# A change to a kernel

A Trainium2 kernel in Tile for eight cores. Each change is traced through the code before it is run; then its result is given, and at the end why.

## The inputs

From the reference program:

~~~python
kernel_name = 'mk_xattn_ffn_d1_seqx_r4_d6382c'
~~~

The reference program's inputs, by name, type and shape, before any split over the cores:

~~~text
x: bfloat16 [64, 128, 256]
ctx_1024: bfloat16 [64, 128, 256]
L0_xattn_Wq: bfloat16 [256, 16]
L0_xattn_bq: bfloat16 [16]
L0_xattn_Wout: bfloat16 [256, 256]
L0_xattn_bout: bfloat16 [256]
L0_ffn_w_gate: bfloat16 [704, 256]
L0_ffn_w_up: bfloat16 [704, 256]
L0_ffn_w_down: bfloat16 [256, 704]
~~~

## The kernel

This version passes the check below.

~~~python
import math
from contextlib import ExitStack
import ml_dtypes
import numpy as np
import concourse.bass as bass
import concourse.tile as tile
from concourse import mybir
from concourse.libnrt import PhysicalAddress, get_dma_mask_from_physical, logical_to_physical_core_id
BF = mybir.dt.bfloat16
F16 = mybir.dt.float16
F32 = mybir.dt.float32
U16 = mybir.dt.uint16
ALU = mybir.AluOpType
ACTF = mybir.ActivationFunctionType
AX = mybir.AxisListType
SHARD = ("core_a", "core_b", "hbm")
GROUPS = [list(range(8))]
K_TOP = int(2 * np.log(512))
NEG = -3.0e38
FLOOR = 16384.0 * 1e-12
MAGIC = 1.5 * 2.0**32
def input_shard_spec():
    return {
        "x": (SHARD, None, None),
        "ctx_1024": (SHARD, None, None),
        "L0_ffn_w_down": (SHARD, None),
    }
def _tables():
    n = 128
    m = np.arange(n)
    freq = np.concatenate([np.arange(65), np.arange(1, 64)])
    is_sin = np.arange(n) >= 65
    ang = 2 * np.pi * np.outer(freq, m) / n
    cosm, sinm = np.cos(ang), np.sin(ang)
    H = np.where(is_sin[:, None], sinm, cosm)
    S = np.zeros((n, n))
    for f in range(1, 64):
        S[f, 64 + f] = 1
        S[64 + f, f] = 1
    g = np.where((freq == 0) | (freq == 64), 1.0, 2.0)[:, None] / n
    sgn = np.where(is_sin, 1.0, -1.0)[:, None]
    noedge = ((freq != 0) & (freq != 64))[:, None]
    M1 = g * cosm / 1024.0
    M2 = sgn * g * sinm / 1024.0 * noedge
    C1 = cosm
    C2 = -sgn * sinm * noedge
    Minv = g * H
    bf = np.concatenate([S.T, Minv.T, np.eye(n)], axis=1).astype(ml_dtypes.bfloat16)
    f32 = np.concatenate([M1, M2, C1, C2], axis=1).astype(np.float32)
    sel = np.zeros((128, 8, 128))
    for b in range(8):
        for k in range(128):
            sel[64 + b * 8 + k % 8, b, k] = 1
    sel = sel.astype(ml_dtypes.bfloat16)
    selt = np.ascontiguousarray(sel[64:].transpose(2, 1, 0))
    sel = sel.reshape(128, 1024)
    return np.ascontiguousarray(H.T).astype(ml_dtypes.bfloat16), bf, f32, sel, selt
def kernel(tc, ins, outs):
    nc = tc.nc
    out = outs[0]
    x, ctx = ins["x"], ins["ctx_1024"]
    ht_np, bf_np, f32_np, sel_np, selt_np = _tables()
    ht_dram = nc.inline_tensor(ht_np, name="tab_ht")
    bf_dram = nc.inline_tensor(bf_np, name="tab_bf")
    f32_dram = nc.inline_tensor(f32_np, name="tab_f32")
    sel_dram = nc.inline_tensor(sel_np, name="tab_sel")
    selt_dram = nc.inline_tensor(selt_np, name="tab_selt")
    ET = mybir.EngineType
    with (
        tc.sbuf_pool(name="cst", bufs=1) as cst,
        tc.sbuf_pool(name="wk", bufs=2) as wk,
        tc.sbuf_pool(name="sm", bufs=2) as sm,
        tc.psum_pool(name="px", bufs=2) as px,
        tc.psum_pool(name="pt", bufs=2) as pt,
        ExitStack() as tail,
    ):
        xt = cst.tile([128, 8, 256], BF, name="xt")
        ct = cst.tile([128, 8, 256], BF, name="ct")
        HT = cst.tile([128, 128], BF, name="HT")
        tb = cst.tile([128, 384], BF, name="tb")
        tf = cst.tile([128, 512], F32, name="tf")
        wq = cst.tile([128, 2, 16], BF, name="wq")
        wo = cst.tile([128, 2, 256], BF, name="wo")
        bq = cst.tile([1, 16], BF, name="bq")
        bo = cst.tile([1, 256], BF, name="bo")
        wraw = cst.tile([128, 704], BF, name="wraw")
        sel = cst.tile([128, 1024], BF, name="sel")
        hqa = cst.tile([128, 8, 768], BF, name="hqa")
        xr = x.rearrange("b m d -> m b d")
        cr = ctx.rearrange("b m d -> m b d")
        nc.sync.dma_start(xt[:, 0:2, :], xr[:, 0:2, :])
        nc.sync.dma_start(xt[:, 2:5, :], xr[:, 2:5, :])
        nc.scalar.dma_start(HT[:], ht_dram[:])
        nc.sync.dma_start(xt[:, 5:8, :], xr[:, 5:8, :])
        nc.scalar.dma_start(ct[:, 0:4, :], cr[:, 0:4, :])
        nc.sync.dma_start(ct[:, 4:8, :], cr[:, 4:8, :])
        nc.sync.dma_start(wq[:], ins["L0_xattn_Wq"].rearrange("(c k) h -> k c h", c=2))
        nc.sync.dma_start(bq[:], ins["L0_xattn_bq"].rearrange("(o h) -> o h", o=1))
        nc.sync.dma_start(tb[:], bf_dram[:])
        pid = nc.sync.partition_id()
        for name, off in (("L0_ffn_w_gate", 0), ("L0_ffn_w_up", 256)):
            wv = ins[name].rearrange("(b j) k -> j b k", j=16)
            for jj in range(2):
                nc.sync.dma_start(
                    wraw[jj * 44 : (jj + 1) * 44, off : off + 256],
                    wv[bass.ds(pid * 2 + jj, 1), :, :].rearrange("j b k -> (j b) k"),
                )
        nc.sync.dma_start(wraw[96:128, :], ins["L0_ffn_w_down"][:, :])
        nc.sync.dma_start(tf[:], f32_dram[:])
        nc.sync.dma_start(wo[:], ins["L0_xattn_Wout"].rearrange("(p l) c -> l p c", p=2))
        nc.sync.dma_start(bo[:], ins["L0_xattn_bout"].rearrange("(o h) -> o h", o=1))
        nc.sync.dma_start(sel[:], sel_dram[:])
        nc.sync.dma_start(hqa[:, :, 704:768], selt_dram[:])
        ST, MINVT, ID = (tb[:, k * 128 : (k + 1) * 128] for k in range(3))
        M1, M2, C1, C2 = (tf[:, k * 128 : (k + 1) * 128] for k in range(4))
        stack = ExitStack()
        pa = stack.enter_context(tc.psum_pool(name="pa", bufs=4))
        stack.enter_context(tc.manual_schedule(engines={ET.PE, ET.Activation, ET.DVE, ET.Pool}))
        avg = cst.tile([128, 128], BF, name="avg")
        nc.vector.memset(avg[:], 1.0 / 256.0)
        hot = cst.tile([128, 512], BF, name="hot")
        nc.vector.memset(hot[:], 0.0)
        epsc = cst.tile([128, 1], F32, name="epsc")
        nc.vector.memset(epsc[:], 1e-5)
        warm = cst.tile([1, 4], F32, name="warm")
        nc.scalar.activation(out=warm[:, 0:1], in_=epsc[0:1, :], func=ACTF.Sqrt)
        ones = cst.tile([8, 128], F32, name="ones")
        nc.vector.memset(ones[:], 1.0)
        onesb = cst.tile([1, 128], BF, name="onesb")
        nc.vector.memset(onesb[:], 0.0)
        nc.vector.memset(onesb[:, 64:128], 1.0)
        e0 = cst.tile([1, 128], BF, name="e0")
        nc.vector.memset(e0[:], 0.0)
        nc.vector.memset(e0[:, 0:1], 128.0)
        half = cst.tile([128, 2, 2], F32, name="half")
        nc.gpsimd.memset(half[:, 0, :], 0.5)
        nc.gpsimd.memset(half[:, 1, :], -0.5)
        wl = cst.tile([128, 16, 44], BF, name="wl")
        nc.gpsimd.memset(wl[:], 0.0)
        wqn = cst.tile([128, 768], BF, name="wqn")
        nc.gpsimd.memset(wqn[:, 704:768], 0.0)
        def warmup(ps, n):
            for _ in range(n):
                nc.tensor.matmul(ps, lhsT=avg[:], rhs=hot[:, 0 : ps.shape[1]], start=True, stop=True, skip_group_check=True)
        w0 = px.tile([128, 512], F32, tag="x1", name="w0")
        warmup(w0[:], 7)
        st = cst.tile([128, 8, 6], F32, name="st")
        mv = cst.tile([128, 8, 2], F32, name="mv")
        sd = cst.tile([128, 8], F32, name="sd")
        rs = cst.tile([128, 8], F32, name="rs")
        hts = cst.tile([128, 8, 128], BF, name="hts")
        wqc = cst.tile([128, 2, 16], BF, name="wqc")
        cf = cst.tile([128, 2, 8, 128], BF, name="cf")
        xf = cst.tile([128, 2, 8, 128], BF, name="xf")
        P = {}
        def bn1(b):
            nc.vector.bn_stats(out=st[:, b, :], in_=xt[:, b, :])
        def ag1(b):
            nc.vector.bn_aggr(out=mv[:, b, :], in_=st[:, b, :])
        def sqrt1(q):
            bs = slice(q * 4, q * 4 + 4)
            nc.scalar.activation(out=sd[:, bs], in_=mv[:, bs, 1], func=ACTF.Sqrt, bias=epsc[:], scale=1.0)
        def rec1(q):
            bs = slice(q * 4, q * 4 + 4)
            nc.vector.reciprocal(out=rs[:, bs], in_=sd[:, bs])
        def hts1(b):
            nc.vector.tensor_scalar(out=hts[:, b, :], in0=HT[:], scalar1=rs[:, b : b + 1], scalar2=None, op0=ALU.mult)
        def dft(key, src, q, rhs):
            ps = [pa.tile([128, 512], F32, tag="d", name="dps") for kc in range(2)]
            for i in range(4):
                for kc in range(2):
                    nc.tensor.matmul(
                        ps[kc][:, i * 128 : (i + 1) * 128],
                        lhsT=src[:, q * 4 + i, kc * 128 : (kc + 1) * 128],
                        rhs=rhs(q * 4 + i),
                        start=True,
                        stop=True,
                    )
            P[key, q] = ps
        def dev(key, dst, q, kc, eng):
            o = dst[:, kc, q * 4 : (q + 1) * 4, :].rearrange("p b r -> p (b r)")
            (nc.scalar.copy if eng is nc.scalar else nc.vector.tensor_copy)(out=o, in_=P[key, q][kc][:])
        def project(src, w, dst):
            nc.tensor.matmul(
                dst, lhsT=e0[:], rhs=bq[:, None, :].to_broadcast([1, 8, 16]),
                start=True, stop=False, skip_group_check=True,
            )
            for b in range(8):
                for kc in range(2):
                    nc.tensor.matmul(
                        dst[:, b * 16 : (b + 1) * 16], lhsT=src[:, kc, b, :], rhs=w[:, kc, :],
                        start=False, stop=(kc == 1 and b == 7), skip_group_check=True,
                    )
        bn1(0)
        bn1(1)
        ag1(0)
        bn1(2)
        ag1(1)
        bn1(3)
        ag1(2)
        ag1(3)
        dft("c", ct, 0, lambda b: HT[:])
        sqrt1(0)
        dev("c", cf, 0, 0, nc.scalar)
        dev("c", cf, 0, 1, nc.scalar)
        dft("c", ct, 1, lambda b: HT[:])
        mps = pt.tile([128, 512], F32, tag="pt", name="mps")
        for kc in range(2):
            nc.tensor.matmul(mps[:, 0:16], lhsT=avg[:], rhs=wq[:, kc, :], start=(kc == 0), stop=(kc == 1))
        warmup(w0[:], 2)
        bn1(4)
        bn1(5)
        ag1(4)
        bn1(6)
        ag1(5)
        bn1(7)
        ag1(6)
        ag1(7)
        sqrt1(1)
        dev("c", cf, 1, 0, nc.scalar)
        dev("c", cf, 1, 1, nc.scalar)
        rec1(0)
        for b in range(4):
            hts1(b)
        rec1(1)
        for b in range(4, 8):
            hts1(b)
        dft("x", xt, 0, lambda b: hts[:, b, :])
        nc.vector.tensor_tensor(
            out=wqc[:], in0=wq[:], in1=mps[:, None, 0:16].to_broadcast([128, 2, 16]), op=ALU.subtract
        )
        dft("x", xt, 1, lambda b: hts[:, b, :])
        bps = px.tile([128, 512], F32, tag="x1", name="bps")
        project(cf, wq, bps[:, 0:128])
        warmup(w0[:], 1)
        dev("x", xf, 0, 1, nc.vector)
        dev("x", xf, 0, 0, nc.scalar)
        bsb = cst.tile([128, 128], BF, name="bsb")
        nc.scalar.copy(out=bsb[:].rearrange("r (p b) -> r p b", p=2), in_=bps[:, 0:128].rearrange("r (b p) -> r p b", p=2))
        b2ps = pt.tile([128, 512], F32, tag="pt", name="b2ps")
        nc.tensor.matmul(b2ps[:, 0:128], lhsT=ST, rhs=bsb[:], start=True, stop=True)
        dev("x", xf, 1, 1, nc.vector)
        dev("x", xf, 1, 0, nc.scalar)
        b2sb = cst.tile([128, 128], BF, name="b2sb")
        nc.scalar.copy(out=b2sb[:], in_=b2ps[:, 0:128])
        warmup(w0[:], 1)
        aps = px.tile([128, 512], F32, tag="x1", name="aps")
        project(xf, wqc, aps[:, 0:128])
        for k in range(2):
            nc.gpsimd.tensor_copy(
                out=wl[0:88, :, k * 16 : (k + 1) * 16],
                in_=wraw[0:88, k * 256 : (k + 1) * 256].rearrange("p (b j) -> p j b", j=16),
            )
        nc.gpsimd.tensor_copy(out=wl[96:128, :, :], in_=wraw[96:128, :].rearrange("p (b j) -> p j b", j=16))
        wa = cst.tile([128, 44], BF, name="wa")
        ws = cst.tile([128, 44], BF, name="ws")
        wr = cst.tile([128, 44], BF, name="wr")
        wt = cst.tile([128, 704], F16, name="wt")
        wtv = wt[:].rearrange("p (j b) -> p j b", b=44)
        wqv = wqn[:, 0:704].rearrange("p (j b) -> p j b", b=44)
        nc.vector.tensor_reduce(
            out=wa[:], in_=wl[:].rearrange("p j b -> p b j"), axis=AX.X, op=ALU.max, apply_absolute_value=True
        )
        nc.vector.tensor_scalar(
            out=ws[:], in0=wa[:], scalar1=16384.0 / 6.0, scalar2=16384.0 * 1e-12, op0=ALU.mult, op1=ALU.max
        )
        T = cst.tile([128, 2], F32, name="T")
        junk = cst.tile([128, 2, 128], F32, name="junk")
        for k, bb in enumerate((bsb, b2sb)):
            nc.vector.tensor_tensor_reduce(
                out=junk[:, k, :].rearrange("r (p b) -> r p b", p=2),
                in0=aps[:, 0:128].rearrange("r (b p) -> r p b", p=2),
                in1=bb[:].rearrange("r (p b) -> r p b", p=2), scale=1.0, scalar=0.0,
                op0=ALU.mult, op1=ALU.add, accum_out=T[:, k : k + 1],
            )
        cps = pt.tile([128, 512], F32, tag="pt", name="cps")
        w1 = pa.tile([128, 512], F32, tag="d", name="w1")
        warmup(w1[:], 1)
        nc.tensor.matmul(cps[0:1, 0:128], lhsT=T[:, 0:1], rhs=M1, start=True, stop=False)
        nc.tensor.matmul(cps[0:1, 0:128], lhsT=T[:, 1:2], rhs=M2, start=False, stop=True)
        with nc.allow_low_precision(reason="bf16 block scale"):
            nc.vector.reciprocal(out=wr[:], in_=ws[:])
        crow = cst.tile([1, 128], F32, name="crow")
        nc.vector.tensor_copy(out=crow[:], in_=cps[0:1, 0:128])
        call = cst.tile([8, 128], F32, name="call")
        with tc.collective(replica_groups=GROUPS, shared_outs=[call[:]], sems=1) as cc:
            inc = cc.remote_dma_broadcast_einops(call[:], crow[:], remote_sem=cc.sems[0], repeat="R p c -> S (R p) c")
            cc.wait_inc(cc.sems[0], inc, acquire=[call[:]])
        nps = [pa.tile([128, 512], F32, tag="d", name="nps") for p in range(2)]
        nx = cst.tile([128, 2, 257], BF, name="nx")
        nsum = cst.tile([128, 2], F32, name="nsum")
        bx = cst.tile([1, 257], BF, name="bx")
        bsum = cst.tile([1, 1], F32, name="bsum")
        for p in range(2):
            nc.tensor.matmul(nps[p][:, 0:256], lhsT=MINVT, rhs=wo[:, p, :], start=True, stop=True)
        nc.scalar.activation(out=warm[:, 1:2], in_=epsc[0:1, :], func=ACTF.Exp)
        for p in range(2):
            nc.scalar.activation(
                out=nx[:, p, 0:256], in_=nps[p][:, 0:256], func=ACTF.Copy, accum_out=nsum[:, p : p + 1]
            )
        nc.scalar.activation(out=bx[:, 0:256], in_=bo[:], func=ACTF.Copy, accum_out=bsum[:])
        nc.gpsimd.tensor_scalar(out=nx[:, :, 256], in0=nsum[:], scalar1=-1.0 / 256.0, scalar2=None, op0=ALU.mult)
        nc.gpsimd.tensor_scalar(out=bx[:, 256:257], in0=bsum[:], scalar1=-1.0 / 256.0, scalar2=None, op0=ALU.mult)
        nc.vector.tensor_tensor(
            out=wtv, in0=wl[:], in1=wr[:, None, :].to_broadcast([128, 16, 44]), op=ALU.mult
        )
        wtu = wt[:].bitcast(U16)
        nc.vector.tensor_scalar(out=wtu, in0=wtu, scalar1=255.0, scalar2=None, op0=ALU.add)
        nc.vector.tensor_scalar(out=wtu, in0=wtu, scalar1=0xFE00, scalar2=None, op0=ALU.bitwise_and)
        nc.vector.tensor_tensor(
            out=wqv, in0=wtv, in1=ws[:, None, :].to_broadcast([128, 16, 44]), op=ALU.mult
        )
        wtmp = cst.tile([128, 4, 128], BF, name="wtmp")
        for k in range(2):
            nc.gpsimd.tensor_copy(
                out=wtmp[0:88, k * 2 : (k + 1) * 2, :].rearrange("p c q -> p (c q)").rearrange("p (j b) -> p j b", b=16),
                in_=wqv[0:88, :, k * 16 : (k + 1) * 16],
            )
        warmup(w1[:], 4)
        sps = pt.tile([128, 512], F32, tag="pt", name="sps")
        cs = sps[:, 0:128]
        nc.tensor.matmul(cs, lhsT=ones[:], rhs=call[:], start=True, stop=True)
        warmup(w1[:], 3)
        wtp = pa.tile([128, 1024], BF, tag="d", name="wtp")
        for k in range(4):
            nc.tensor.transpose(wtp[:, k * 88 : (k + 1) * 88], wtmp[0:88, k, :], ID[0:88, 0:88])
        for ic in range(6):
            nc.tensor.transpose(
                wtp[:, 352 + ic * 32 : 352 + (ic + 1) * 32],
                wqn[96:128, ic * 128 : (ic + 1) * 128],
                ID[96:128, 96:128],
            )
        m8 = cst.tile([128, 16], F32, name="m8")
        c2 = cst.tile([128, 128], F32, name="c2")
        c3 = cst.tile([128, 128], F32, name="c3")
        nmx = cst.tile([128, 1], F32, name="nmx")
        ex = cst.tile([128, 3, 128], F32, name="ex")
        es = cst.tile([128, 4], F32, name="es")
        jk = cst.tile([128, 3, 128], F32, name="jk")
        nc.vector.max(out=m8[:, 0:8], in_=cs)
        nc.vector.tensor_scalar(out=nmx[:], in0=m8[:, 0:1], scalar1=-1.0, scalar2=None, op0=ALU.mult)
        nc.vector.match_replace(out=c2[:], in_to_replace=m8[:, 0:8], in_values=cs, imm_value=NEG)
        nc.scalar.activation(out=ex[:, 0, :], in_=cs, func=ACTF.Exp, bias=nmx[:], scale=1.0)
        nc.scalar.activation(out=warm[:, 2:3], in_=epsc[0:1, :], func=ACTF.Silu)
        nc.vector.max(out=m8[:, 8:16], in_=c2[:])
        nc.vector.memset(m8[:, K_TOP:16], NEG)
        nc.gpsimd.tensor_tensor(out=ex[:, 1, :], in0=ex[:, 0, :], in1=C1, op=ALU.mult)
        nc.gpsimd.tensor_tensor(out=ex[:, 2, :], in0=ex[:, 0, :], in1=C2, op=ALU.mult)
        nc.vector.match_replace(out=c3[:], in_to_replace=m8[:, 8:16], in_values=c2[:], imm_value=NEG)
        def top(k):
            nc.vector.scalar_tensor_tensor(
                out=jk[:, k, :], in0=c3[:], scalar=-1.0e38, in1=ex[:, k, :], op0=ALU.is_le, op1=ALU.mult,
                accum_out=es[:, k : k + 1],
            )
        uu = cst.tile([128, 2, 2, 128], BF, name="uu")
        nc.gpsimd.memset(uu[:, :, :, 0:64], 0.0)
        def mix(k):
            nc.vector.tensor_scalar(
                out=uu[:, k, :, 64:128], in0=(bsb, b2sb)[k][:].rearrange("r (p b) -> r p b", p=2),
                scalar1=es[:, k + 1 : k + 2], scalar2=es[:, 3:4], op0=ALU.mult, op1=ALU.mult,
            )
        xc = cst.tile([128, 8, 256], BF, name="xc")
        def xc1(b):
            nc.vector.tensor_scalar(
                out=xc[:, b, :], in0=xt[:, b, :], scalar1=mv[:, b, 0:1], scalar2=None, op0=ALU.subtract
            )
        wsh = cst.tile([128, 544], BF, name="wsh")
        nc.scalar.copy(out=wsh[:], in_=wtp[:, 0:544])
        wall = cst.tile([128, 8, 544], BF, name="wall")
        with tc.collective(replica_groups=GROUPS, shared_outs=[wall[:]], sems=1, stream="w") as cc:
            inc = cc.remote_dma_broadcast_einops(wall[:], wsh[:], remote_sem=cc.sems[0], repeat="R p f -> S p R f")
            cc.wait_inc(cc.sems[0], inc, acquire=[wall[:]])
        top(0)
        top(1)
        nc.vector.reciprocal(out=es[:, 3:4], in_=es[:, 0:1])
        top(2)
        mix(0)
        mix(1)
        xc1(0)
        ap_ = pt.tile([128, 512], F32, tag="pt", name="ap_")
        warmup(w1[:], 5)
        mp_ = pa.tile([128, 512], F32, tag="d", name="mp_")
        def amm(dst, c0, c1, k):
            for p in range(2):
                nc.tensor.matmul(
                    dst, lhsT=uu[:, k, p, :], rhs=nx[:, p, c0:c1],
                    start=False, stop=(k == 1 and p == 1), skip_group_check=True,
                )
        nc.tensor.matmul(
            ap_[:, 0:256], lhsT=onesb[:], rhs=bx[:, 0:256], start=True, stop=False, skip_group_check=True
        )
        nc.tensor.matmul(
            mp_[:, 0:1], lhsT=onesb[:], rhs=bx[:, 256:257], start=True, stop=False, skip_group_check=True
        )
        amm(mp_[:, 0:1], 256, 257, 0)
        amm(ap_[:, 0:256], 0, 256, 0)
        amm(mp_[:, 0:1], 256, 257, 1)
        amm(ap_[:, 0:256], 0, 256, 1)
        na = cst.tile([128, 1], F32, name="na")
        nc.vector.tensor_copy(out=na[:], in_=mp_[:, 0:1])
        Ac = cst.tile([128, 256], BF, name="Ac")
        nc.scalar.activation(
            out=Ac[:], in_=ap_[:, 0:256], func=ACTF.Identity, bias=na[:], scale=1.0
        )
        xc1(1)
        xc1(2)
        A = cst.tile([128, 256], BF, name="A")
        nc.vector.tensor_copy(out=A[64:128, :], in_=ap_[64:128, 0:256])
        nc.gpsimd.tensor_copy(out=wall[64:128, :, 512:544], in_=A[64:128, :].rearrange("p (r c) -> p r c", r=8))
        stack.close()
        pgu = tail.enter_context(tc.psum_pool(name="pgu", bufs=2))
        UNITS = ((0,), (1, 2), (3, 4), (5, 6), (7,))
        NU = len(UNITS)
        osb = [cst.tile([128, 256], BF, name=f"osb{b}") for b in range(8)]
        recv = [cst.tile([128, 7, 256], BF, name=f"recv{b}") for b in range(8)]
        V = {}
        def on(fn):
            def run(t, *a):
                if 0 <= t < NU:
                    fn(t, len(UNITS[t]), *a)
            return run
        def identity(ps, src, t, n, stop):
            b0 = UNITS[t][0]
            nc.tensor.matmul(
                ps, lhsT=ID, rhs=src[:, b0 : b0 + n, :].rearrange("p b d -> p (b d)"),
                start=True, stop=stop, skip_group_check=True,
            )
        @on
        def x1mm(t, n):
            x1 = px.tile([128, 512], F32, tag="x1", name="x1")
            identity(x1[:, 0 : n * 256], xc, t, n, False)
            for k, b in enumerate(UNITS[t]):
                nc.tensor.matmul(
                    x1[:, k * 256 : (k + 1) * 256],
                    lhsT=sel[:, b * 128 : (b + 1) * 128],
                    rhs=Ac[:],
                    start=False, stop=(k == n - 1), skip_group_check=True,
                )
            V["x1", t] = x1
        @on
        def bn(t, n):
            ss = sm.tile([128, n], F32, tag="ss", name="ss")
            for k in range(n):
                sj = wk.tile([128, 256], BF, tag="sj", name="sj")
                nc.scalar.activation(
                    out=sj[:], in_=V["x1", t][:, k * 256 : (k + 1) * 256], func=ACTF.Square, accum_out=ss[:, k : k + 1]
                )
            V["ss", t] = ss
        def raw(t):
            return t < 1
        @on
        def rstd(t, n):
            c = FLOOR**2 if raw(t) else 1.0
            ve = sm.tile([128, n], F32, tag="ve", name="ve")
            nc.gpsimd.tensor_scalar(
                out=ve[:], in0=V["ss", t][:], scalar1=c / 256.0, scalar2=c * 1e-5, op0=ALU.mult, op1=ALU.add
            )
            rs2 = sm.tile([128, n], F32, tag="rs2", name="rs2")
            nc.gpsimd.tensor_tensor(out=rs2[:], in0=ve[:], in1=half[:, 0 if raw(t) else 1, 0:n], op=ALU.pow)
            V["rs", t] = rs2
        @on
        def rg(t, n):
            ri = sm.tile([128, n], F32, tag="ri", name="ri")
            nc.vector.reciprocal(out=ri[:], in_=V["rs", t][:])
            rgt = sm.tile([128, n], F32, tag="rg", name="rgt")
            nc.gpsimd.tensor_scalar(out=rgt[:], in0=ri[:], scalar1=FLOOR, scalar2=None, op0=ALU.mult)
            V["rg", t] = rgt
        @on
        def xq(t, n):
            q = wk.tile([128, n, 256], BF, tag="xq", name="xq")
            for k in range(n):
                nc.scalar.activation(
                    out=q[:, k, :].rearrange("p (j b) -> p j b", b=16),
                    in_=V["x1", t][:, k * 256 : (k + 1) * 256].rearrange("p (b j) -> p j b", j=16),
                    func=ACTF.Copy, scale=1.0 if raw(t) else V["rs", t][:, k : k + 1],
                )
            V["x", t] = q
        def q_red(key, t, n, nb, k0, k1):
            if k0 == 0:
                V[key + "a", t] = sm.tile([128, n, nb], BF, tag=key + "a", name="av")
            nc.vector.tensor_reduce(
                out=V[key + "a", t][:, k0:k1, :],
                in_=V[key, t][:, k0:k1, :].rearrange("p t (j b) -> p t b j", b=nb),
                axis=AX.X, op=ALU.max, apply_absolute_value=True,
            )
        def q_s(key, t, n, nb, k0=0, k1=None):
            k1 = n if k1 is None else k1
            if k0 == 0:
                V[key + "s", t] = sm.tile([128, n, nb], BF, tag=key + "s", name="s")
            nc.vector.tensor_scalar(
                out=V[key + "s", t][:, k0:k1, :], in0=V[key + "a", t][:, k0:k1, :], scalar1=16384.0 / 6.0,
                scalar2=FLOOR, op0=ALU.mult, op1=ALU.max,
            )
        def q_r(key, t, n, nb, k0=0, k1=None):
            k1 = n if k1 is None else k1
            if k0 == 0:
                V[key + "r", t] = sm.tile([128, n, nb], BF, tag=key + "r", name="r")
                V[key + "t", t] = wk.tile([128, n, 16 * nb], F16, tag=key + "t", name="tt")
            with nc.allow_low_precision(reason="bf16 block scale"):
                nc.vector.reciprocal(out=V[key + "r", t][:, k0:k1, :], in_=V[key + "s", t][:, k0:k1, :])
        def q_t(key, t, k, nb, eng):
            eng.tensor_tensor(
                out=V[key + "t", t][:, k, :].rearrange("p (j b) -> p j b", b=nb),
                in0=V[key, t][:, k, :].rearrange("p (j b) -> p j b", b=nb),
                in1=V[key + "r", t][:, k, None, :].to_broadcast([128, 16, nb]),
                op=ALU.mult,
            )
        def q_m(key, t, k0=0, k1=None):
            tu = V[key + "t", t][:, k0:k1, :].bitcast(U16)
            nc.vector.tensor_scalar(out=tu, in0=tu, scalar1=MAGIC, scalar2=-MAGIC, op0=ALU.add, op1=ALU.add)
        def q_o(key, t, k, nb, dst, eng):
            eng.tensor_tensor(
                out=dst.rearrange("p (j b) -> p j b", b=nb),
                in0=V[key + "t", t][:, k, :].rearrange("p (j b) -> p j b", b=nb),
                in1=V[key + "s", t][:, k, None, :].to_broadcast([128, 16, nb]),
                op=ALU.mult,
            )
        xred = on(lambda t, n: q_red("x", t, n, 16, 0, n))
        @on
        def xs(t, n):
            if not raw(t):
                q_s("x", t, n, 16)
                return
            s = sm.tile([128, n, 16], BF, tag="xs", name="s")
            for k in range(n):
                nc.vector.tensor_scalar(
                    out=s[:, k, :], in0=V["xa", t][:, k, :], scalar1=16384.0 / 6.0,
                    scalar2=V["rs", t][:, k : k + 1], op0=ALU.mult, op1=ALU.max,
                )
            V["xs", t] = s
        xr = on(lambda t, n: q_r("x", t, n, 16))
        xmag = on(lambda t, n: q_m("x", t))
        hred = on(lambda t, n, k: q_red("h", t, n, 44, k, k + 1) if k < n else None)
        hs = on(lambda t, n, *k: q_s("h", t, n, 44, *k))
        hr = on(lambda t, n, *k: q_r("h", t, n, 44, *k))
        hmag = on(lambda t, n, *k: q_m("h", t, *k))
        @on
        def xt_(t, n, eng):
            for k in range(n):
                q_t("x", t, k, 16, eng)
        @on
        def xo(t, n, eng):
            xqq = wk.tile([128, n, 256], BF, tag="xqq", name="xqq")
            for k in range(n):
                q_o("x", t, k, 16, xqq[:, k, :], eng)
            V["xqq", t] = xqq
        @on
        def xtr(t, n):
            xtp = pt.tile([128, 1024], BF, tag="pt", name="xtp")
            for k in range(n):
                for kc in range(2):
                    s = k * 2 + kc
                    nc.tensor.transpose(xtp[:, s * 128 : (s + 1) * 128], V["xqq", t][:, k, kc * 128 : (kc + 1) * 128], ID)
            V["xtp", t] = xtp
        @on
        def xqT(t, n):
            q = wk.tile([128, n * 2, 128], BF, tag="xqT", name="xqT")
            nc.vector.tensor_copy(out=q[:].rearrange("p s q -> p (s q)"), in_=V["xtp", t][:, 0 : n * 256])
            V["xT", t] = q
            V["h", t] = wk.tile([128, n, 704], BF, tag="h", name="h")
        @on
        def gmm(t, n, c):
            if c >= 2 * n:
                return
            k, hf = divmod(c, 2)
            gu = pgu.tile([128, 2, 512], F32, tag="gu", name="gu")
            for w in range(2):
                for kc in range(2):
                    nc.tensor.matmul(
                        gu[:, w, 0:352],
                        lhsT=V["xT", t][:, k * 2 + kc, :],
                        rhs=wall[:, hf * 4 : (hf + 1) * 4, (w * 2 + kc) * 88 : (w * 2 + kc + 1) * 88],
                        start=(kc == 0),
                        stop=(kc == 1),
                    )
            V["gu", t, c] = gu
            V["last"] = gu
        @on
        def gact(t, n, c):
            if c >= 2 * n:
                return
            gu = V["gu", t, c]
            sc = V["rg", t][:, c // 2 : c // 2 + 1] if raw(t) else 1.0
            sg = wk.tile([128, 352], BF, tag="sg", bufs=4, name="sg")
            nc.scalar.activation(out=sg[:], in_=gu[:, 0, 0:352], func=ACTF.Silu, scale=sc)
            yv = wk.tile([128, 352], BF, tag="yv", bufs=4, name="yv")
            nc.scalar.activation(out=yv[:], in_=gu[:, 1, 0:352], func=ACTF.Copy, scale=sc)
            V["sg", t, c] = sg, yv
        @on
        def gmul(t, n, c, eng):
            if c >= 2 * n:
                return
            k, hf = divmod(c, 2)
            sg, yv = V["sg", t, c]
            eng.tensor_tensor(out=V["h", t][:, k, hf * 352 : (hf + 1) * 352], in0=sg[:], in1=yv[:], op=ALU.mult)
        @on
        def ht(t, n, k):
            if k < n:
                q_t("h", t, k, 44, nc.vector)
        @on
        def ho(t, n, k):
            if k < n:
                q_o("h", t, k, 44, hqa[:, UNITS[t][k], 0:704], nc.vector)
        @on
        def ho_part(t, n, j0, j1):
            c0, c1 = j0 * 44, j1 * 44
            nc.vector.tensor_tensor(
                out=hqa[:, UNITS[t][0], c0:c1].rearrange("p (j b) -> p j b", b=44),
                in0=V["ht", t][:, 0, c0:c1].rearrange("p (j b) -> p j b", b=44),
                in1=V["hs", t][:, 0, None, :].to_broadcast([128, j1 - j0, 44]),
                op=ALU.mult,
            )
        @on
        def ymm(t, n):
            ys = []
            if t < 2:
                y = px.tile([128, 512], F32, tag="x1", name="y")
                ys = [y[:, k * 256 : (k + 1) * 256] for k in range(n)]
            for k, b in enumerate(UNITS[t]):
                if t == 3:
                    y = pgu.tile([128, 2, 512], F32, tag="gu", name="y")
                    ys.append(y[:, 0, 0:256])
                elif t >= 2:
                    y = px.tile([128, 512], F32, tag="x1", name="y")
                    ys.append(y[:, 0:256])
                nc.tensor.matmul(ys[k], lhsT=ID, rhs=xt[:, b, :], start=(k == 0 or t >= 2), stop=False, skip_group_check=True)
            V["y", t] = ys
        @on
        def htr(t, n, k, c0=0, c1=6):
            if k >= n:
                return
            htp = pt.tile([128, 1024], BF, tag="pt", name="htp")
            for ic in range(c0, c1):
                nc.tensor.transpose(
                    htp[:, (ic - c0) * 128 : (ic - c0 + 1) * 128], hqa[:, UNITS[t][k], ic * 128 : (ic + 1) * 128], ID
                )
            V["htp", t, k, c0] = htp
        @on
        def hTe(t, n, k, c0=0, c1=6, eng=None):
            if k >= n:
                return
            if c0 == 0 and c1 == 6:
                V["hT", t, k] = wk.tile([128, 6, 128], BF, tag="hT", name="hT")
            (nc.vector.tensor_copy if eng is nc.vector else nc.scalar.copy)(
                out=V["hT", t, k][:, c0:c1, :].rearrange("p s q -> p (s q)"),
                in_=V["htp", t, k, c0][:, 0 : (c1 - c0) * 128],
            )
        @on
        def down(t, n, k, c0=0, c1=6):
            if k >= n:
                return
            for ic in range(c0, c1):
                nc.tensor.matmul(
                    V["y", t][k],
                    lhsT=V["hT", t, k][:, ic, :],
                    rhs=wall[:, :, 352 + ic * 32 : 352 + (ic + 1) * 32],
                    start=False,
                    stop=(ic == c1 - 1),
                    skip_group_check=True,
                )
        @on
        def oev(t, n, k):
            if k < n:
                nc.scalar.copy(out=osb[UNITS[t][k]][:], in_=V["y", t][k])
        def keep(n):
            warmup(V["last"][:, 0, 352:512], n)
        ov = out.rearrange("(r g) m d -> g m r d", r=8)
        def send(cc, *bs):
            for arm in tc.SwitchCoreId([mybir.EngineType.Pool, mybir.EngineType.SP], n=256):
                rank = arm.logical % 8
                root = arm.logical - rank
                phys = [logical_to_physical_core_id(root + q, arm.node_id_4, trn_type="TRN2") for q in range(8)]
                pa_ = PhysicalAddress.from_phys(phys[0], node_id=arm.node_id_4)
                masks = [get_dma_mask_from_physical(p, phys[0]) for p in phys]
                if rank == 0 and bs[0] == 0:
                    cc.wait_entry_barrier(synchronizes=[r[:] for r in recv])
                for i, b in enumerate(bs):
                    if rank == 0:
                        nc.sync.dma_start(ov[b][:, 0, :], osb[b][:])
                        inc = sum(bin(m).count("1") for m in masks[1:])
                        cc.wait_inc(cc.sems[b], inc, acquire=[recv[b][:]])
                        nc.sync.dma_start(ov[b][:, 1:8, :], recv[b][:])
                    else:
                        cc.remote_dma(
                            recv[b][:, rank - 1],
                            osb[b][:],
                            remote_sem=cc.sems[b],
                            pid=pa_.pnc,
                            routing_id=pa_.rid,
                            dma_engine_mask=masks[rank],
                            **({"local_sem": cc.sems[8 + i]} if bs[0] == 5 else {}),
                        )
                if bs[0] == 5 and rank:
                    for i, b in enumerate(bs):
                        cc.wait_inc(
                            cc.sems[8 + i], bin(masks[rank]).count("1"), acquire_for_writing=[osb[b][:]],
                            block_collective=True,
                        )
        ve_, gp_ = nc.vector, nc.gpsimd
        with (
            tc.collective(replica_groups=GROUPS, shared_outs=[r[:] for r in recv], sems=11, stream="o") as cc,
            tc.manual_schedule(engines={ET.PE, ET.Activation, ET.DVE, ET.Pool, ET.SP}),
        ):
            dm = pgu.tile([128, 2, 512], F32, tag="gu", name="dm")
            x1mm(0)
            bn(0)
            rstd(0)
            xq(0)
            x1mm(1)
            warmup(dm[:, 0, :], 4)
            xred(0)
            xc1(3)
            xs(0)
            bn(1)
            rstd(1)
            xc1(4)
            xr(0)
            rg(0)
            x1mm(2)
            bn(2)
            rstd(2)
            xq(1)
            warmup(dm[:, 0, :], 3)
            xt_(0, ve_)
            xc1(5)
            xmag(0)
            xc1(6)
            xo(0, ve_)
            xtr(0)
            warmup(dm[:, 0, :], 1)
            xred(1)
            xqT(0)
            xs(1)
            xc1(7)
            xr(1)
            gmm(0, 0)
            gact(0, 0)
            xt_(1, ve_)
            gmm(0, 1)
            gact(0, 1)
            xq(2)
            xmag(1)
            gmul(0, 0, ve_)
            xo(1, ve_)
            xtr(1)
            gmul(0, 1, ve_)
            xqT(1)
            gmm(1, 0)
            gmm(1, 1)
            x1mm(3)
            gact(1, 0)
            gmm(1, 2)
            gact(1, 1)
            bn(3)
            rstd(3)
            gact(1, 2)
            gmm(1, 3)
            gact(1, 3)
            hred(0, 0)
            xred(2)
            hs(0)
            xs(2)
            hr(0)
            xr(2)
            gmul(1, 0, ve_)
            xt_(2, ve_)
            ht(0, 0)
            xmag(2)
            xo(2, gp_)
            gmul(1, 1, ve_)
            hmag(0)
            gmul(1, 2, gp_)
            ho(0, 0)
            gmul(1, 3, ve_)
            xtr(2)
            xqT(2)
            for t in (1, 2):
                xq(t + 2)
                if t == 2:
                    oev(0, 0)
                    send(cc, 0)
                hred(t, 0)
                xred(t + 2)
                gmm(t + 1, 0)
                gact(t + 1, 0)
                gmm(t + 1, 1)
                htr(t - 1, 0)
                gmul(t + 1, 0, gp_)
                gact(t + 1, 1)
                hTe(t - 1, 0)
                hred(t, 1)
                xs(t + 2)
                hs(t)
                xr(t + 2)
                gmm(t + 1, 2)
                gmul(t + 1, 1, gp_)
                gact(t + 1, 2)
                x1mm(t + 3)
                htr(t - 1, 1)
                ymm(t - 1)
                xt_(t + 2, ve_)
                hr(t)
                xmag(t + 2)
                hTe(t - 1, 1)
                bn(t + 3)
                rstd(t + 3)
                xo(t + 2, gp_)
                down(t - 1, 0)
                gmul(t + 1, 2, gp_)
                gmm(t + 1, 3)
                gact(t + 1, 3)
                gmul(t + 1, 3, gp_)
                ht(t, 0)
                ht(t, 1)
                hmag(t)
                ho(t, 0)
                xtr(t + 2)
                down(t - 1, 1)
                xqT(t + 2)
                ho(t, 1)
            oev(1, 0)
            oev(1, 1)
            send(cc, 1, 2)
            gmm(4, 0)
            gact(4, 0)
            gmul(4, 0, gp_)
            gmm(4, 1)
            gact(4, 1)
            gmul(4, 1, gp_)
            htr(2, 0)
            ymm(2)
            htr(2, 1)
            hTe(2, 0)
            down(2, 0)
            hTe(2, 1)
            down(2, 1)
            oev(2, 0)
            oev(2, 1)
            send(cc, 3, 4)
            hred(3, 0)
            hred(3, 1)
            hs(3, 0, 1)
            hs(3, 1, 2)
            hr(3, 0, 1)
            hr(3, 1, 2)
            ht(3, 0)
            hred(4, 0)
            hmag(3, 0, 1)
            ht(3, 1)
            ho(3, 0)
            hmag(3, 1, 2)
            hs(4)
            ho(3, 1)
            hr(4)
            ht(4, 0)
            hmag(4)
            ho_part(4, 9, 16)
            ho_part(4, 0, 9)
            ymm(3)
            htr(3, 0)
            hTe(3, 0)
            htr(3, 1)
            down(3, 0)
            hTe(3, 1)
            oev(3, 0)
            ymm(4)
            down(3, 1)
            oev(3, 1)
            htr(4, 0, 3, 6)
            htr(4, 0, 0, 3)
            V["hT", 4, 0] = wk.tile([128, 6, 128], BF, tag="hT", name="hT")
            hTe(4, 0, 3, 6, ve_)
            hTe(4, 0, 0, 3)
            down(4, 0, 3, 6)
            down(4, 0, 0, 3)
            oev(4, 0)
            send(cc, 5, 6, 7)
~~~

## The check

Each version is built for the chip and then run in the instruction-level simulator with its race detector on. The run must end, and the outputs must be finite and agree with the reference within bounds. A version can fail by a data race, a semaphore race, a deadlock, NaN or inf, wrong values, a read of memory that it has not written, or a refusal by the build. The simulator fills memory that was never written with NaN and refuses most reads of bytes that still belong to an earlier tile. Tile gives a tile its slot at its first write; tiles of one tag take their slots in the order in which the code first writes them, while other ready work may be reordered; a deadlock over slots is found when the kernel is built.

## Change 1, to the kernel above

~~~diff
--- before.py
+++ after.py
@@ -443,20 +443,20 @@
             for k in range(n):
                 sj = wk.tile([128, 256], BF, tag="sj", name="sj")
                 nc.scalar.activation(
-                    out=sj[:], in_=V["x1", t][:, k * 256 : (k + 1) * 256], func=ACTF.Square, accum_out=ss[:, k : k + 1]
+                    out=sj[:], in_=V["x1", t][:, k * 256 : (k + 1) * 256], func=ACTF.Square,
+                    scale=(FLOOR if raw(t) else 1.0) / 16.0, accum_out=ss[:, k : k + 1],
                 )
             V["ss", t] = ss
         def raw(t):
             return t < 1
         @on
         def rstd(t, n):
+            rs2 = sm.tile([128, n], F32, tag="rs2", name="rs2")
             c = FLOOR**2 if raw(t) else 1.0
-            ve = sm.tile([128, n], F32, tag="ve", name="ve")
-            nc.gpsimd.tensor_scalar(
-                out=ve[:], in0=V["ss", t][:], scalar1=c / 256.0, scalar2=c * 1e-5, op0=ALU.mult, op1=ALU.add
-            )
-            rs2 = sm.tile([128, n], F32, tag="rs2", name="rs2")
-            nc.gpsimd.tensor_tensor(out=rs2[:], in0=ve[:], in1=half[:, 0 if raw(t) else 1, 0:n], op=ALU.pow)
+            nc.gpsimd.scalar_tensor_tensor(
+                out=rs2[:], in0=V["ss", t][:], scalar=c * 1e-5, in1=half[:, 0 if raw(t) else 1, 0:n],
+                op0=ALU.add, op1=ALU.pow,
+            )
             V["rs", t] = rs2
         @on
         def rg(t, n):
@@ -713,13 +713,13 @@
             xs(0)
             bn(1)
             rstd(1)
+            xq(1)
             xc1(4)
             xr(0)
             rg(0)
             x1mm(2)
             bn(2)
             rstd(2)
-            xq(1)
             warmup(dm[:, 0, :], 3)
             xt_(0, ve_)
             xc1(5)
@@ -742,7 +742,9 @@
             xmag(1)
             gmul(0, 0, ve_)
             xo(1, ve_)
+            keep(12)
             xtr(1)
+            keep(8)
             gmul(0, 1, ve_)
             xqT(1)
             gmm(1, 0)
@@ -755,7 +757,9 @@
             rstd(3)
             gact(1, 2)
             gmm(1, 3)
+            keep(8)
             gact(1, 3)
+            xq(3)
             hred(0, 0)
             xred(2)
             hs(0)
@@ -773,9 +777,9 @@
             ho(0, 0)
             gmul(1, 3, ve_)
             xtr(2)
+            keep(4)
             xqT(2)
             for t in (1, 2):
-                xq(t + 2)
                 if t == 2:
                     oev(0, 0)
                     send(cc, 0)
@@ -784,38 +788,41 @@
                 gmm(t + 1, 0)
                 gact(t + 1, 0)
                 gmm(t + 1, 1)
-                htr(t - 1, 0)
+                gact(t + 1, 1)
                 gmul(t + 1, 0, gp_)
-                gact(t + 1, 1)
-                hTe(t - 1, 0)
                 hred(t, 1)
                 xs(t + 2)
                 hs(t)
                 xr(t + 2)
+                x1mm(t + 3)
+                bn(t + 3)
+                gmul(t + 1, 1, gp_)
+                rstd(t + 3)
+                htr(t - 1, 0)
+                hTe(t - 1, 0)
                 gmm(t + 1, 2)
-                gmul(t + 1, 1, gp_)
                 gact(t + 1, 2)
-                x1mm(t + 3)
-                htr(t - 1, 1)
-                ymm(t - 1)
+                gmm(t + 1, 3)
                 xt_(t + 2, ve_)
                 hr(t)
                 xmag(t + 2)
+                ymm(t - 1)
+                htr(t - 1, 1)
+                gact(t + 1, 3)
                 hTe(t - 1, 1)
-                bn(t + 3)
-                rstd(t + 3)
+                down(t - 1, 0)
                 xo(t + 2, gp_)
-                down(t - 1, 0)
                 gmul(t + 1, 2, gp_)
-                gmm(t + 1, 3)
-                gact(t + 1, 3)
                 gmul(t + 1, 3, gp_)
+                xq(t + 3)
                 ht(t, 0)
                 ht(t, 1)
                 hmag(t)
                 ho(t, 0)
+                keep(2)
                 xtr(t + 2)
                 down(t - 1, 1)
+                keep(4)
                 xqT(t + 2)
                 ho(t, 1)
             oev(1, 0)
~~~

### Trace

Step 1. The hunks, in order.
- `bn`: the Square activation gains `scale=(FLOOR if raw(t) else 1.0) / 16.0`. Touches `sj`, `ss` and the `x1` bank read.
- `rstd`: tile `ve` and two Pool instructions become one `nc.gpsimd.scalar_tensor_tensor` into `rs2`, reading `ss` and `half`.
- `xq(1)` moves up, behind `rstd(1)`.
- `keep(12)` and `keep(8)` go in around `xtr(1)`; they write columns 352:512 of the newest `gu` tile.
- `keep(8)` goes in between `gmm(1, 3)` and `gact(1, 3)`; `xq(3)` is pulled out of the loop.
- `keep(4)` follows `xtr(2)`; the loop head loses `xq(t + 2)`.
- Loop body: `gact`, `gmul`, `x1mm`, `bn`, `rstd`, `htr`, `hTe`, `ymm`, `down` and `gmm(t+1, 3)` are reordered; `xq(t + 3)`, `keep(2)` and `keep(4)` are added. Among the tags touched: `x1`, `pt`, `gu`, `xq`, `rs2`, `ss`, `sj`, `sg`, `yv`, `h`, `hT`.

Step 2. Does the new arithmetic equal the old? Formerly ve = c/256·Σx² + c·1e-5. Square of (s·x) with s = 1/16 sums to Σx²/256, and c = 1 adds 1e-5. For t = 0, s = FLOOR/16 gives FLOOR²·Σx²/256, and c = FLOOR² multiplies the epsilon. The exponent is 0.5 for raw and -0.5 otherwise, unchanged. Magnitudes: FLOOR = 1.6384e-8, s ≈ 1.02e-9, squares near 1e-18, c·1e-5 ≈ 2.7e-21; all are normal fp32 numbers. `sj` in bf16 has the same exponent range and no reader. The accumulator adds fp32 results, as the Trainium skill's activation-table page says, so bf16 `sj` does not round the sum. The values agree.

Step 3. Is `raw` defined when `bn` calls it? The `def raw(t)` is below `bn`, but the first call `bn(0)` comes after every definition in the same function. The name resolves.

Step 4. Are the operands of the Pool instruction legal? `ss`, `half` and `rs2` are all SBUF, fp32, shape [128, n], starting at partition 0; Pool touches no PSUM here. It computes (in0 add scalar) pow in1, the wanted order of operands. Pow with a tensor exponent already ran on Pool as `tensor_tensor`. The Trainium skill does not say whether Pool takes this fused form, so a refusal by the builder remains a small open risk. `half` is memset over both of its rows for both columns by `nc.gpsimd.memset(half[:, 0, :], 0.5)` and its partner, so nothing is unwritten.

Step 5. Can a slot of `x1` (2 slots) wait for a later instruction? First writes are x1(0), x1(1), x1(2), x1(3), x1(4), y(0), y(1), then the later y tiles.
- x1(2) needs `xq(0)`: earlier.
- x1(3) needs `bn(1)` and `xq(1)`: both earlier, with `xq(1)` now earlier still.
- x1(4), now at t = 1 behind `xr(3)`, needs `xq(2)`: before the loop.
- y(0) at `ymm(0)`, t = 1, needs x1(3) freed by `bn(3)` and `xq(3)`; the new `xq(3)` stands before the loop.
- y(1) at t = 2 needs x1(4) freed by `xq(4)`, which is `xq(t + 3)` at t = 1.
- At t = 2, x1mm(5), bn(5), rstd(5) and xq(5) fall to `if 0 <= t < NU`.
- `ymm(2)` needs `oev(0, 0)` and `oev(1, *)`: earlier.
Every release precedes its claimant.

Step 6. Is each `xq` still made once, before its use? Calls: 0, 1, 2, 3 before the loop, 4 at t = 1. `xred(3)` at t = 1 and `xred(4)` at t = 2 find their tiles. Tag `xq` has 2 slots: xq(2) needs `xt_(0)`, xq(3) needs `xt_(1)`, xq(4) needs `xt_(2)`; all are written earlier. `rs2`: tile 2 needs `xs(0)` and `rg(0)`, tile 3 needs `xq(1)`, tile 4 needs `xq(2)`; all earlier. `ss`: each is read by its own `rstd`, before the second next `bn`. The scale of `xq(1)` comes from Pool through `V["rs", 1]`, a tracked read, and `rstd(1)` depends on nothing behind `xq(1)`.

Step 7. What does `keep` hit? The slice has shape [128, 160]; rhs is `hot[:, 0:160]`, memset to zero, and `avg` is set. The slots alternate: dm 0, (0,0) 1, (0,1) 0, (1,0) 1, (1,1) 0, (1,2) 1, (1,3) 0, (2,0) 1. `V["last"]` is always the newest tile, so its slot cannot have passed on: `keep(12)` and `keep(8)` use (0,1), and the next claimant `gmm(1, 0)` takes the other slot. At t = 1 `keep(2)` and `keep(4)` use (2,3), while `gmm(3, 0)` takes (2,2)'s slot.

Step 8. Does start=True in `keep` spoil the gate sums? The PSUM page of the Trainium skill says `first_mm` clears bits, not data, over the bank. Both groups of the tile have stopped: `gmm` runs `stop=(kc == 1)` for each w before returning, and PE matmuls run in program order. Columns 0:352 keep their data.

Step 9. Bank 0 of that tile is also read by the Silu, so could PE and ScalarE collide? The tracker for PSUM serializes two engines on one bank within a tensor. For `keep(12)` the PE waits for Silu of (0,1); for `keep(8)` before `gact(1, 3)` the Silu waits for the last warmup. Both directions follow code order. `keep(2)` waits for `gact(t + 1, 3)`, which precedes it.

Step 10. Loop queues, t = 1. PE: gmm(2,0), gmm(2,1), x1mm(4), htr(0,0), gmm(2,2), gmm(2,3), ymm(0), down(0,0), keep, xtr(3), keep. gmm(2,2) needs gact(2,0), and gmm(2,3) needs gact(2,1); both are earlier. ACT: gact 0, gact 1, bn(4), hTe(0,0), gact 2, gact 3, xq(4). Pool: gmul 0, gmul 1, rstd(4), xo(3), gmul 2, gmul 3. No arrow runs backward. At t = 2, htr(1,0) and htr(1,1) read `ho(1, *)` from t = 1.

Step 11. Other rings. `sg` and `yv` have 4 slots: gact(2,3) needs gmul(1,3), before the loop; gact(3,*) needs gmul(2,*) of t = 1. `pt` at t = 2: htp(1,0), htp(1,1), then xtp(4), which needs hTe(1,0), earlier. `hT`: (1,1) needs down(0,0) of t = 1; (2,0) needs down(1,0). Both clear.

Step 12. Does moving `ymm` or `down` break an accumulation? y(1) holds both halves: k = 0 starts, k = 1 overwrites on cleared bits, and only `down(1, 0)` and `down(1, 1)` follow in that bank. The `keep` matmuls touch pgu banks. `down(1, 0)` follows both `ymm(1)` and `hTe(1, 0)`.

Step 13. Weighing. No ring, bank or value fault turned up. The riskiest new access is `keep(8)` writing the bank that `gact(1, 3)` reads next; the finished group (`stop=(kc == 1)`) and the tracked bank order close it. The remaining doubt is the builder's view of Pool's fused pow. The version is expected to pass.

Verdict before the run: it passes the check (chance of passing: 84 in 100).

### Result

The version was refused by the build.

~~~text
ValueError: I-475: Engine Pool is invalid for TensorScalarPtr instruction. Must be DVE. A scalar_tensor_tensor runs only on the Vector engine (DVE), and the compiler refuses the program. Use nc.vector.scalar_tensor_tensor
~~~

## Trying a fix

The builder's message about instruction I-475 says that Pool may not run a TensorScalarPtr instruction, the kind that `scalar_tensor_tensor` becomes; only the Vector engine may. The change's `nc.gpsimd.scalar_tensor_tensor` in `rstd` sets it off, the refusal that step 4 left open as a small risk. The kernel's other `scalar_tensor_tensor`, in `top`, is already on `nc.vector`. A repair that stays on Pool has to supply (ss + c * 1e-5) pow half in forms that Pool accepts. The kernel above ran `tensor_scalar` and a `tensor_tensor` with `ALU.pow` there. The new Square scale already supplies the factor c / 256, so the first instruction only adds. Moving the fused form to `nc.vector` would also answer the message, but no printed line shows pow there, and it would put new work into the hand-ordered Vector queue.

~~~diff
--- before.py
+++ after.py
@@ -454,8 +454,7 @@
             rs2 = sm.tile([128, n], F32, tag="rs2", name="rs2")
             c = FLOOR**2 if raw(t) else 1.0
-            nc.gpsimd.scalar_tensor_tensor(
-                out=rs2[:], in0=V["ss", t][:], scalar=c * 1e-5, in1=half[:, 0 if raw(t) else 1, 0:n],
-                op0=ALU.add, op1=ALU.pow,
-            )
+            ve = sm.tile([128, n], F32, tag="ve", name="ve")
+            nc.gpsimd.tensor_scalar(out=ve[:], in0=V["ss", t][:], scalar1=c * 1e-5, scalar2=None, op0=ALU.add)
+            nc.gpsimd.tensor_tensor(out=rs2[:], in0=ve[:], in1=half[:, 0 if raw(t) else 1, 0:n], op=ALU.pow)
             V["rs", t] = rs2
         @on
~~~

Both Pool forms occur in the kernel that passes, so this refusal should not return. The `ve` ring has its two small slots again, written and read only by Pool in code order, so it adds no wait across engines and no space beyond the first kernel. Values match: the scaled sum plus c * 1e-5, then the same exponent. What remains is a fault that the refusal hid in the reordered loop or the `keep` matmuls; recounted rings and queues show none. Chance of passing: 88 in 100.

The patched version passed the check.

The run confirms that the build accepts `rstd` as two Pool instructions and that the reordered schedule, the `keep` calls and the Square's `scale=` pass together; none was tested alone, and the patched version was not run on a chip. The patch cures the fault for the check and adds no cross-engine order. It gives up the single fused instruction. No run tested the fused form on `nc.vector`.

## Why change 1 failed

The rule that decides the case is the builder's: a `scalar_tensor_tensor` is accepted only on the Vector engine, and that its ALU operation already ran on Pool in another instruction does not settle that. It comes from the message. Before the change `rstd` kept to it, because the compute calls that the passing kernel issues on Pool are only `tensor_scalar`, `tensor_tensor`, `tensor_copy` and `memset`.

On a chip. The build refuses this version, so no program exists and nothing reaches a chip.

The trace in hindsight. Step 4 visited the place and weighed it wrongly. It checked memory, dtype, shape and start partition, then rested on "Pow with a tensor exponent already ran on Pool as `tensor_tensor`". That shows the ALU operation on Pool, not the instruction. It did name a refusal as "a small open risk", yet step 13 still expected a pass, and the verdict put it at 84 in 100. The printed code gave a warning short of proof: `top` issues its `scalar_tensor_tensor` on `nc.vector`, and `rstd` spent two Pool instructions where one fused one would do.

Step 2's arithmetic holds: FLOOR/16 is about 1.02e-9 and c·1e-5 about 2.7e-21 for t = 0. The patched version keeps that `scale=` and passes. Steps 5 to 12 named no second fault in the schedule, and the patched version passes with the same order.

To carry over. When a change fuses two Pool instructions into one, check that the fused instruction itself is accepted on Pool; that its ALU operation already runs there in another instruction does not show it. A `scalar_tensor_tensor` is accepted only on the Vector engine.
